# Attention score matmuls: contraction rows of the stacked Q and K operands padded to 96, and the next group's row-max matmuls re-spread over the softmax steps

A Trainium2 kernel in raw Bass, reviewed for correctness before it was run.

## The reference

~~~python
import numpy as np
import jax
import jax.numpy as jnp
def _softmax(x, axis=-1):
    return jax.nn.softmax(x, axis=axis)
def _gelu(x):
    return jax.nn.gelu(x, approximate=True)
def _silu(x):
    return jax.nn.silu(x)
def _sigmoid(x):
    return jax.nn.sigmoid(x)
def _layernorm(x, axis=-1, eps=1e-05):
    m = jnp.mean(x, axis=axis, keepdims=True)
    v = jnp.var(x, axis=axis, keepdims=True)
    return (x - m) / jnp.sqrt(v + eps)
def _scatter_add(tgt, idx, src, axis=0):
    return tgt.at[idx].add(src)
def _segment_sum(src, seg, n):
    return jax.ops.segment_sum(src, seg, n)
kernel_name = 'mk_seq_postln_d2_jaxref_r4_633cd6'
def setup_inputs(seed: int=0):
    np.random.seed(seed)
    _w = jnp.asarray
    def _L0_attn_setup():
        import jax, jax.numpy as jnp
        import numpy as np
        DELTA_SCALE = 0.99
        DELTA_MIN = 0.01
        def _scan_combine(left, right):
            a_l, u_l = left
            a_r, u_r = right
            return (a_l * a_r, a_r * u_l + u_r)
        key = jax.random.key(seed)
        ks = jax.random.split(key, 6)
        B, S, Dm, N = (8, 1024, 256, 16)
        x = jax.random.normal(ks[0], (B, S, Dm), dtype=jnp.float32)
        A = jax.random.normal(ks[1], (N,), dtype=jnp.float32) * 0.1 - 1.0
        W_b = jax.random.normal(ks[2], (N, Dm), dtype=jnp.float32) / np.sqrt(Dm)
        b_b = jnp.zeros((N,), dtype=jnp.float32)
        W_c = jax.random.normal(ks[3], (Dm, N), dtype=jnp.float32) / np.sqrt(N)
        b_c = jnp.zeros((Dm,), dtype=jnp.float32)
        D = jnp.ones((Dm,), dtype=jnp.float32)
        W_t = jax.random.normal(ks[4], (1, Dm), dtype=jnp.float32) / np.sqrt(Dm)
        b_t = jnp.zeros((1,), dtype=jnp.float32)
        W_o = jax.random.normal(ks[5], (Dm, Dm), dtype=jnp.float32) / np.sqrt(Dm)
        b_o = jnp.zeros((Dm,), dtype=jnp.float32)
        return {'x': x, 'A': A, 'W_b': W_b, 'b_b': b_b, 'W_c': W_c, 'b_c': b_c, 'D': D, 'W_t': W_t, 'b_t': b_t, 'W_o': W_o, 'b_o': b_o}
    _L0_attn_in = _L0_attn_setup()
    def _L0_ffn_setup():
        import jax, jax.numpy as jnp
        import numpy as np
        E = 8
        D = 256
        H = 512
        TOP_K = 2
        key = jax.random.key(seed)
        k_x, k_g, k_w1, k_w2 = jax.random.split(key, 4)
        B, S = (4, 512)
        inp = {'input': jax.random.normal(k_x, (B, S, D), dtype=jnp.float32), 'Wg': jax.random.normal(k_g, (D, E), dtype=jnp.float32) * 0.02, 'W1': jax.random.normal(k_w1, (E, D, H), dtype=jnp.float32) * 0.02, 'b1': jnp.zeros((E, H), dtype=jnp.float32), 'W2': jax.random.normal(k_w2, (E, H, D), dtype=jnp.float32) * 0.02, 'b2': jnp.zeros((E, D), dtype=jnp.float32)}
        return inp
    _L0_ffn_in = _L0_ffn_setup()
    def _L1_attn_setup():
        import jax, jax.numpy as jnp
        import numpy as np
        D = 256
        H = 16
        DH = D // H
        key = jax.random.key(seed)
        ks = jax.random.split(key, 7)
        s = 0.02
        return {'z': jax.random.normal(ks[0], (8, 256, D), dtype=jnp.float32), 'ln_w': jnp.ones((D,), dtype=jnp.float32), 'ln_b': jnp.zeros((D,), dtype=jnp.float32), 'W_qkv': jax.random.normal(ks[1], (D, 3 * D), dtype=jnp.float32) * s, 'b_qkv': jnp.zeros((3 * D,), dtype=jnp.float32), 'W_proj': jax.random.normal(ks[2], (D, D), dtype=jnp.float32) * s, 'b_proj': jnp.zeros((D,), dtype=jnp.float32)}
    _L1_attn_in = _L1_attn_setup()
    def _L1_ffn_setup():
        import jax, jax.numpy as jnp
        import numpy as np
        BLOCK = 16
        _GRID = jnp.array([0.0, 0.5, 1.0, 1.5, 2.0, 3.0, 4.0, 6.0], dtype=jnp.float32)
        _MID = jnp.array([0.25, 0.75, 1.25, 1.75, 2.5, 3.5, 5.0], dtype=jnp.float32)
        def fp4_quant_dequant(x):
            shape = x.shape
            xb = x.reshape(shape[:-1] + (shape[-1] // BLOCK, BLOCK))
            scale = jnp.max(jnp.abs(xb), axis=-1, keepdims=True) / 6.0
            scale = jnp.maximum(scale, jnp.float32(1e-12))
            xn = xb / scale
            idx = jnp.searchsorted(_MID, jnp.abs(xn))
            q = _GRID[idx] * jnp.sign(xn) * scale
            return q.reshape(shape)
        def fp4_linear(x, w):
            xq = fp4_quant_dequant(x)
            wq = fp4_quant_dequant(w)
            return jnp.einsum('bsk,nk->bsn', xq, wq)
        key = jax.random.key(seed)
        k1, k2, k3, k4 = jax.random.split(key, 4)
        H, I = (256, 704)
        x = jax.random.normal(k1, (4, 1024, H), dtype=jnp.float32)
        w_gate = jax.random.normal(k2, (I, H), dtype=jnp.float32) * 0.02
        w_up = jax.random.normal(k3, (I, H), dtype=jnp.float32) * 0.02
        w_down = jax.random.normal(k4, (H, I), dtype=jnp.float32) * 0.02
        return {'x': x, 'w_gate': w_gate, 'w_up': w_up, 'w_down': w_down}
    _L1_ffn_in = _L1_ffn_setup()
    _d = {'L0_attn_x': _L0_attn_in['x'], 'L0_attn_A': _L0_attn_in['A'], 'L0_attn_W_b': _L0_attn_in['W_b'], 'L0_attn_b_b': _L0_attn_in['b_b'], 'L0_attn_W_c': _L0_attn_in['W_c'], 'L0_attn_b_c': _L0_attn_in['b_c'], 'L0_attn_D': _L0_attn_in['D'], 'L0_attn_W_t': _L0_attn_in['W_t'], 'L0_attn_b_t': _L0_attn_in['b_t'], 'L0_attn_W_o': _L0_attn_in['W_o'], 'L0_attn_b_o': _L0_attn_in['b_o'], 'L0_ffn_Wg': _L0_ffn_in['Wg'], 'L0_ffn_W1': _L0_ffn_in['W1'], 'L0_ffn_b1': _L0_ffn_in['b1'], 'L0_ffn_W2': _L0_ffn_in['W2'], 'L0_ffn_b2': _L0_ffn_in['b2'], 'L1_attn_ln_w': _L1_attn_in['ln_w'], 'L1_attn_ln_b': _L1_attn_in['ln_b'], 'L1_attn_W_qkv': _L1_attn_in['W_qkv'], 'L1_attn_b_qkv': _L1_attn_in['b_qkv'], 'L1_attn_W_proj': _L1_attn_in['W_proj'], 'L1_attn_b_proj': _L1_attn_in['b_proj'], 'L1_ffn_w_gate': _L1_ffn_in['w_gate'], 'L1_ffn_w_up': _L1_ffn_in['w_up'], 'L1_ffn_w_down': _L1_ffn_in['w_down']}
    _x0 = _d['L0_attn_x']
    _d['L0_attn_x'] = jax.random.normal(jax.random.fold_in(jax.random.key(seed), 1), (4, 1024, 256), dtype=_x0.dtype)
    del _x0
    return _d
def reference(L0_attn_x, L0_attn_A, L0_attn_W_b, L0_attn_b_b, L0_attn_W_c, L0_attn_b_c, L0_attn_D, L0_attn_W_t, L0_attn_b_t, L0_attn_W_o, L0_attn_b_o, L0_ffn_Wg, L0_ffn_W1, L0_ffn_b1, L0_ffn_W2, L0_ffn_b2, L1_attn_ln_w, L1_attn_ln_b, L1_attn_W_qkv, L1_attn_b_qkv, L1_attn_W_proj, L1_attn_b_proj, L1_ffn_w_gate, L1_ffn_w_up, L1_ffn_w_down):
    def _L0_attn_ref(x, A, W_b, b_b, W_c, b_c, D, W_t, b_t, W_o, b_o):
        import jax, jax.numpy as jnp
        import numpy as np
        DELTA_SCALE = 0.99
        DELTA_MIN = 0.01
        def _scan_combine(left, right):
            a_l, u_l = left
            a_r, u_r = right
            return (a_l * a_r, a_r * u_l + u_r)
        delta = jax.nn.sigmoid(jnp.einsum('bsd,od->bso', x, W_t) + b_t)
        delta = delta * DELTA_SCALE + DELTA_MIN
        Bu = jnp.einsum('bsd,nd->bsn', x, W_b) + b_b
        A_exp = jnp.exp(A[None, None, :] * delta)
        _, h = jax.lax.associative_scan(_scan_combine, (A_exp, Bu), axis=1)
        outputs = jnp.einsum('bsn,dn->bsd', h, W_c) + b_c
        y = outputs + x * D[None, None, :]
        y = jnp.einsum('bsd,od->bso', y, W_o) + b_o
        return y
    def _L0_ffn_ref(input, Wg, W1, b1, W2, b2):
        import jax, jax.numpy as jnp
        import numpy as np
        E = 8
        D = 256
        H = 512
        TOP_K = 2
        logits = jnp.einsum('bsd,de->bse', input, Wg)
        probs = jax.nn.softmax(logits, axis=-1)
        top_vals, top_idx = jax.lax.top_k(probs, TOP_K)
        top_vals = top_vals / jnp.sum(top_vals, axis=-1, keepdims=True)
        onehot = jax.nn.one_hot(top_idx, E, dtype=input.dtype)
        mask = jnp.sum(onehot, axis=2)
        scores = jnp.sum(onehot * top_vals[..., None], axis=2)
        xm = input[None] * jnp.moveaxis(mask, -1, 0)[..., None]
        h = jnp.einsum('ebsd,edh->ebsh', xm, W1) + b1[:, None, None, :]
        h = jax.nn.relu(h)
        y = jnp.einsum('ebsh,ehd->ebsd', h, W2) + b2[:, None, None, :]
        out = jnp.sum(y * jnp.moveaxis(scores, -1, 0)[..., None], axis=0)
        return out
    def _L1_attn_ref(z, ln_w, ln_b, W_qkv, b_qkv, W_proj, b_proj):
        import jax, jax.numpy as jnp
        import numpy as np
        D = 256
        H = 16
        DH = D // H
        b, n, d = z.shape
        mu = jnp.mean(z, axis=-1, keepdims=True)
        var = jnp.var(z, axis=-1, keepdims=True)
        zn = (z - mu) / jnp.sqrt(var + 1e-05) * ln_w + ln_b
        qkv = (zn @ W_qkv + b_qkv).reshape(b, n, 3, H, DH)
        q = qkv[:, :, 0].transpose(0, 2, 1, 3)
        k = qkv[:, :, 1].transpose(0, 2, 1, 3)
        v = qkv[:, :, 2].transpose(0, 2, 1, 3)
        scale = 1.0 / jnp.sqrt(jnp.asarray(DH, dtype=z.dtype))
        scores = jnp.einsum('bhqd,bhkd->bhqk', q, k) * scale
        attn = jax.nn.softmax(scores, axis=-1)
        msa = jnp.einsum('bhqk,bhkd->bhqd', attn, v)
        msa_cat = msa.transpose(0, 2, 1, 3).reshape(b, n, d)
        out = msa_cat @ W_proj + b_proj
        return z + out
    def _L1_ffn_ref(x, w_gate, w_up, w_down):
        import jax, jax.numpy as jnp
        import numpy as np
        BLOCK = 16
        _GRID = jnp.array([0.0, 0.5, 1.0, 1.5, 2.0, 3.0, 4.0, 6.0], dtype=jnp.float32)
        _MID = jnp.array([0.25, 0.75, 1.25, 1.75, 2.5, 3.5, 5.0], dtype=jnp.float32)
        def fp4_quant_dequant(x):
            shape = x.shape
            xb = x.reshape(shape[:-1] + (shape[-1] // BLOCK, BLOCK))
            scale = jnp.max(jnp.abs(xb), axis=-1, keepdims=True) / 6.0
            scale = jnp.maximum(scale, jnp.float32(1e-12))
            xn = xb / scale
            idx = jnp.searchsorted(_MID, jnp.abs(xn))
            q = _GRID[idx] * jnp.sign(xn) * scale
            return q.reshape(shape)
        def fp4_linear(x, w):
            xq = fp4_quant_dequant(x)
            wq = fp4_quant_dequant(w)
            return jnp.einsum('bsk,nk->bsn', xq, wq)
        gate = fp4_linear(x, w_gate)
        y = fp4_linear(x, w_up)
        h = jax.nn.silu(gate) * y
        return fp4_linear(h, w_down)
    x = L0_attn_x
    x = _layernorm(x + _L0_attn_ref(x, L0_attn_A, L0_attn_W_b, L0_attn_b_b, L0_attn_W_c, L0_attn_b_c, L0_attn_D, L0_attn_W_t, L0_attn_b_t, L0_attn_W_o, L0_attn_b_o), axis=-1)
    x = _layernorm(x + _L0_ffn_ref(x, L0_ffn_Wg, L0_ffn_W1, L0_ffn_b1, L0_ffn_W2, L0_ffn_b2), axis=-1)
    x = _layernorm(x + _L1_attn_ref(x, L1_attn_ln_w, L1_attn_ln_b, L1_attn_W_qkv, L1_attn_b_qkv, L1_attn_W_proj, L1_attn_b_proj), axis=-1)
    x = _layernorm(x + _L1_ffn_ref(x, L1_ffn_w_gate, L1_ffn_w_up, L1_ffn_w_down), axis=-1)
    return x
_drawn_inputs = setup_inputs
def setup_inputs(seed=0):
    import zlib
    import numpy as np
    out = dict(_drawn_inputs(seed))
    spreads = {'L0_attn_b_b': (0.0, 0.1),
     'L0_attn_b_c': (0.0, 0.1),
     'L0_attn_D': (1.0, 0.2),
     'L0_attn_b_o': (0.0, 0.1),
     'L0_ffn_b1': (0.0, 0.357),
     'L0_ffn_b2': (0.0, 0.1),
     'L1_attn_ln_w': (1.0, 0.6),
     'L1_attn_ln_b': (0.0, 0.8),
     'L1_attn_b_qkv': (0.0, 0.494),
     'L1_attn_b_proj': (0.0, 0.286)}
    factors = {'L1_attn_W_qkv': 5.798, 'L1_attn_W_proj': 3.19}
    for name, (base, spread) in spreads.items():
        noise = np.random.default_rng([zlib.crc32(name.encode()), seed]).standard_normal(out[name].shape)
        drawn = base * np.exp(spread * noise) if base else spread * noise
        out[name] = jnp.asarray(drawn.astype(out[name].dtype))
    for name, factor in factors.items():
        out[name] = (out[name] * factor).astype(out[name].dtype)
    return out
~~~

## The kernel before

This version passed the check below.

Parts that the change does not touch are left out, as marked.

~~~python
from contextlib import ExitStack
import numpy as np
import concourse.bass as bass
from concourse import mybir
F32 = mybir.dt.float32
F32R = mybir.dt.float32r
U32 = mybir.dt.uint32
ALU = mybir.AluOpType
ACT = mybir.ActivationFunctionType
AX = mybir.AxisListType
P = 128
B, S, D = 4, 1024, 256
N = 16
TT = S // P
DC = D // P
HALF = 512
NH = S // HALF
E, HID = 8, 512
HC = HID // P
HEADS, DH = 16, 16
G = 4
NG = HEADS // G
CH = P // DH
KT = S // P
STACK = 4 * DH
KROWS = STACK + 2
I = 704
IH = I // 2
BLK = 16
IC = (I + P - 1) // P
WP = 88
WT = I // WP
LN_EPS = 1e-5
STEP = float(2 ** 22 + 16)
BIG = 3.0e38
class Flow:
    def __init__(self, sem, per):
        self.sem, self.per, self.seen = sem, per, 0
    def inc(self, ins, times=1, by=1):
        ins.then_inc(self.sem, by)
        self.seen += times * by
    def wait(self, eng, b, n):
        eng.wait_ge(self.sem, b * self.per + n)
def transformer(nc, xT, state_cols, WtT, WbT, Wc4, WoT, Dv, bo, sel, Wg, W1, b1, W2, b2, rev,
                lnw_d, lnb_d, Wqkv, bqkv_d, Wproj, bproj, w_gate, w_up, w_down, ident_d, out):
    ctx = ExitStack()
    with ctx:
        def sb(name, shape, dt=F32):
            return ctx.enter_context(nc.sbuf_tensor(name, shape, dt))
        def sem(name):
            return ctx.enter_context(nc.semaphore(name))
        ident = sb("ident", [P, P])
        ones_row = sb("ones_row", [1, P])
        Gm = sb("Gm", [P, DC, D])
        Hm = sb("Hm", [32, D])
        wg_sb = sb("wg_sb", [P, DC, E])
        b1_sb = sb("b1_sb", [P, E * HC])
        b2_sb = sb("b2_sb", [E, D])
        rev_sb = sb("rev_sb", [P, TT, E])
        lnw = sb("lnw", [P, DC])
        lnb = sb("lnb", [P, DC])
        wqkv = sb("wqkv", [P, DC, 3 * D])
        bqkv = sb("bqkv", [P, 3 * DC])
        wproj = sb("wproj", [P, DC, D])
        bproj_sb = sb("bproj_sb", [1, D])
        wgT = sb("wgT", [P, DC, I])
        wuT = sb("wuT", [P, DC, I])
        wdT = sb("wdT", [P, IC, D])
        X = sb("X", [P, TT, D])
        XT = sb("XT", [P, DC, S])
        st = sb("st", [P, TT, 6])
        mv = sb("mv", [P, TT, 2])
        ve = sb("ve", [P, TT])
        lnv = sb("lnv", [P, TT])
        y0 = sb("y0", [P, TT])
        yt = sb("yt", [P, TT])
        rstd = sb("rstd", [P, TT])
        rt = sb("rt", [P, 8, TT, E])
        r1 = sb("r1", [P, 8, TT])
        Sc = sb("Sc", [P, TT, E])
        Qs = sb("Qs", [KROWS, 2, G, S], F32R)
        Ks = sb("Ks", [KROWS, 2, G, S], F32R)
        Qh = sb("Qh", [P, DC, S], F32R)
        Kh = sb("Kh", [P, DC, S], F32R)
        Ql1 = sb("Ql1", [P, S])
        Kl1 = sb("Kl1", [P, S])
        V = sb("V", [P, KT, HEADS, 32])
        Pb = sb("Pb", [P, 2, G, HALF])
        OT = sb("OT", [P, NG, S])
        MX = sb("MX", [P, TT, G, 2])
        NM = sb("NM", [P, TT, G])
        NMs = sb("NMs", [P, TT, G, 2], F32R)
        MR = sb("MR", [2 * G, S], F32R)
        zr = sb("zr", [2, 2, 256])
        rc = sb("rc", [P, HEADS])
        R = OT[:, 0:2, :].rearrange("p g s -> p (g s)").rearrange("p (t d) -> p t d", t=TT)
        Vf = V[:, :, :, :].rearrange("p k h c -> p (k h c)")
        OTf = OT[:, :, :].rearrange("p g s -> p (g s)")
        Pf = [Pb[:, k, :, :].rearrange("p g n -> p (g n)") for k in range(2)]
        R2 = Vf[:, 0:TT * D].rearrange("p (t d) -> p t d", t=TT)
        W1r = [Pb[:, k, 0:2, :] for k in range(2)]
        W2r = [Pf[k][:, 2 * HALF:].rearrange("p (c d) -> p c d", d=D) for k in range(2)]
        HTb = [OTf[:, 2 * S:].rearrange("p (c n) -> p c n", n=HALF), Vf[:, 0:2 * S].rearrange("p (c n) -> p c n", n=HALF)]
        ST = Vf[0:E, 2 * S:3 * S]
        hst = Vf[0:32, 2 * S:3 * S]
        Ql = [OT[:, 3, :], Ql1[:, :]]
        Kl = [OT[:, 2, :], Kl1[:, :]]
        QX = Pb[:, 0, 0, :]
        ON = [Pb[:, k, 0, 0:D] for k in range(2)]
        MT = XT
        XQ = Pf[0]
        XW = Pf[1]
        SGb, Hb, qn_h, qm_h, HQ = (OTf[:, k * I:(k + 1) * I] for k in range(5))
        HT = Pf[1][:, 0:IC * P].rearrange("p (c n) -> p c n", c=IC)
        qmx = sb("qmx", [P, TT * D // BLK])
        qsc = sb("qsc", [P, TT * D // BLK])
        qin = sb("qin", [P, TT * D // BLK])
        PS = ctx.enter_context(nc.psum_tensor("PS", [P, 8, HALF], F32))
        def h_dram(name, shape):
            return nc.dram_tensor(name, shape, F32, kind="Internal").ap()
        h_all = h_dram("h_all", [B * 32, S])
        s_const = sem("s_const")
        s_pro = sem("s_pro")
        s_proA = sem("s_proA")
        s_proT = sem("s_proT")
        s_hst = sem("s_hst")
        s_wq = sem("s_wq")
        s_wtr = sem("s_wtr")
        s_wev = sem("s_wev")
        s_one = sem("s_one")
        GS = 16 * (8 * G + 1)
        UN = TT * G * 2
        flows = dict(
            xin=16 * 2, l0=TT, rcp=TT, ve=5, rs=10, xn=TT * 5, trp=4 * 2 + 4, xt=4 * 2 + 4,
            lg=1, dd=1, ee=1, sc=1, stp=1, stv=1, b2p=TT,
            wld0=E * 16, wld1=E * 16, hp=E * 8, hv=4 + E * 8, yp=E * TT, yv=(E + 1) * TT,
            qkp=8, qka=8, qkv=8, vp=TT, vv=TT, stk0=2 * GS, stk1=2 * GS, mrow=16 * G * NG,
            ap=UN * NG, mx=UN * NG, nms=NG, mtp=NG * 2, mtv=NG * 2,
            bp=32 * NG, ex=32 * NG, pv=16 * NG, ov=2 * NG,
            op=TT, on=TT, mp=TT, mt=TT, pr=TT, rr=TT,
            xq=1, gup=TT, sg=TT, hh=TT, hq=TT, htp=TT, htv=TT, dp=TT, dr=TT,
            outd=16, chain=0,
        )
        F = {k: Flow(sem("f_" + k), v) for k, v in flows.items()}
        CHAIN = 159
        F["chain"].per = CHAIN
        spare = {k: sem("s_held_" + k) for k in ("sp", "pool", "act", "dve")}
        def hold(eng, name):
            eng.sem_inc(spare[name], 1)
        block = ctx.enter_context(nc.Block())
        xT_all = Qh[:, :, :].bitcast(F32)
        hh_sb = OTf[:, 0:S]
        aa = OTf[:, 2 * S + HALF:3 * S + HALF]
        bu = Vf[:, 3 * S:4 * S]
        wt_sb = Vf[:, 0:64].rearrange("p (c n) -> p c n", c=DC)
        wb_sb = Vf[:, 64:128].rearrange("p (c n) -> p c n", c=DC)
        wc_sb = Vf[:, 128:192].rearrange("p (c n) -> p c n", c=DC)
        wo_sb = Vf[:, 192:192 + 2 * D].rearrange("p (c n) -> p c n", c=DC)
        cols = sb("cols", [P, 7])
        bo_sb = sb("bo_sb", [1, D])
        sel_sb = sb("sel_sb", [1, 32])
        WN = [Pf[0][0:WP, :].rearrange("p (t k) -> p t k", t=WT),
              Pf[1][0:WP, :].rearrange("p (t k) -> p t k", t=WT),
              OTf[:, S:S + DC * I].rearrange("p (t k) -> p t k", t=DC)]
        WQ1 = Vf[:, S:3 * S]
        WQ2 = XT[:, :, :].rearrange("p c s -> p (c s)")
        turns = []
        for w, wT in enumerate((wgT, wuT)):
            for c in range(DC):
                for a in range(2):
                    turns.append(([(0, P, q * WP, WN[w][:, 4 * a + q, c * P:(c + 1) * P], WP) for q in range(4)],
                                  wT[:, c, a * IH:(a + 1) * IH], P, IH))
        for c in range(IC):
            k = min(P, I - c * P)
            turns.append(([(0, k, q * P, WN[2][:, q, c * P:c * P + k], P) for q in range(DC)], wdT[0:k, c, :], k, D))
        N_CONST = 16 * 22
        PRO_END = 130
        @block.sync
        def _(sp):
            def load(dst, src):
                sp.dma_start(dst, src).then_inc(s_const, 16)
            load(wt_sb, WtT.rearrange("(c p) n -> p c n", p=P))
            load(wb_sb, WbT.rearrange("(c p) n -> p c n", p=P))
            load(wc_sb, Wc4.rearrange("(c p) n -> p c n", p=P))
            load(wo_sb, WoT.rearrange("(c p) n -> p c n", p=P))
            load(cols[:, 0:4], state_cols)
            load(cols[:, 4:6], Dv)
            load(bo_sb[:, :], bo)
            load(sel_sb[:, :], sel)
            load(ident[:, :], ident_d)
            load(wg_sb[:, :, :], Wg.rearrange("(c p) n -> p c n", p=P))
            load(b1_sb[:, :], b1)
            load(b2_sb[:, :], b2)
            load(rev_sb[:, :, :], rev.rearrange("p (t e) -> p t e", t=TT))
            load(lnw[:, :], lnw_d)
            load(lnb[:, :], lnb_d)
            load(wqkv[:, :, :], Wqkv.rearrange("(c p) n -> p c n", p=P))
            load(bqkv[:, :], bqkv_d)
            load(wproj[:, :, :], Wproj.rearrange("(c p) n -> p c n", p=P))
            load(bproj_sb[:, :], bproj)
            load(WN[0], w_gate.rearrange("(t p) k -> p t k", p=WP))
            load(WN[1], w_up.rearrange("(t p) k -> p t k", p=WP))
            load(WN[2], w_down.rearrange("(t p) k -> p t k", p=P))
            for b in range(B):
                if b:
                    sp.wait_ge(s_proT, 1 + 2 * b)
                sp.dma_start(xT_all, xT.rearrange("(c p) s -> p c s", p=P)[:, :, b * S:(b + 1) * S]
                             ).then_inc(s_wq, 16)
            sp.wait_ge(s_one, 2)
            for k in range(2):
                for j in range(G):
                    for h in range(S // 256):
                        sp.dma_start(Ks[STACK:KROWS, k, j, h * 256:(h + 1) * 256].bitcast(F32), zr[:, 1, :]
                                     ).then_inc(s_one, 16)
            sp.wait_ge(s_pro, 100)
            sp.dma_start(h_all, hh_sb).then_inc(s_hst, 16)
            sp.wait_ge(s_hst, 16)
            sp.wait_ge(s_wev, len(turns))
            with sp.Fori(0, B) as b:
                f = F["xin"]
                f.inc(sp.dma_start(XT[:, :, :], xT.rearrange("(c p) s -> p c s", p=P)[:, :, bass.ds(b * S, S)]), by=16)
                f.inc(sp.dma_start(hst, h_all[bass.ds(b * 32, 32), :]), by=16)
                for e in range(E):
                    k = e % 2
                    if e >= 2:
                        F["yp"].wait(sp, b, (e - 1) * TT)
                    F[f"wld{k}"].inc(sp.dma_start(W1r[k], W1[e].rearrange("(c p) n -> p c n", p=P)), by=16)
                    F[f"wld{k}"].inc(sp.dma_start(W2r[k], W2[e].rearrange("(c p) n -> p c n", p=P)), by=16)
                F["qkv"].wait(sp, b, 8)
                for g in range(NG):
                    k = g % 2
                    if g >= 2:
                        F["pv"].wait(sp, b, 16 * (g - 1))
                    for j in range(G):
                        h = G * g + j
                        c, r = h // CH, (h % CH) * DH
                        qh, kh = Qh[r:r + DH, c, :].bitcast(F32), Kh[r:r + DH, c, :].bitcast(F32)
                        ql, kl = Ql[c][r:r + DH, :], Kl[c][r:r + DH, :]
                        for row, (qp, kp) in enumerate(((qh, kh), (ql, kh), (qh, kl), (ql, kl))):
                            for dst, src in ((Qs, qp), (Ks, kp)):
                                F[f"stk{k}"].inc(sp.dma_start(dst[row * DH:(row + 1) * DH, k, j, :].bitcast(F32), src), by=16)
                    F[f"stk{k}"].inc(sp.dma_start(
                        Qs[STACK:KROWS, k, :, :].rearrange("p g (h n) -> p (g h) n", n=256).bitcast(F32),
                        zr[:, 0:1, :].to_broadcast([2, G * S // 256, 256])), by=16)
                F["dr"].wait(sp, b, TT)
                F["xn"].wait(sp, b, 5 * TT)
                F["outd"].inc(sp.dma_start(out.rearrange("(n p) d -> p n d", p=P)[:, bass.ds(b * TT, TT), :],
                                           X[:, :, :]), by=16)
                F["outd"].wait(sp, b, 16)
                hold(sp, "sp")
        @block.gpsimd
        def _(pool):
            pool.memset(zr[:, 0, :], 0.0).then_inc(s_one, 1)
            pool.memset(zr[:, 1, :], 1.0).then_inc(s_one, 1)
            with pool.Fori(0, B) as b:
                for g in range(NG):
                    F["mtv"].wait(pool, b, 2 * g + 2)
                    F["ap"].wait(pool, b, UN * (g + 1))
                    hold(pool, "pool")
                    for j in range(G):
                        F["mrow"].inc(pool.dma_start(Qs[STACK:KROWS, g % 2, j, :].bitcast(F32), MR[2 * j:2 * j + 2, :].bitcast(F32)), by=16)
            pool.wait_ge(s_one, 2 + 16 * 2 * G * (S // 256))
        @block.scalar
        def _(act):
            act.preload_act_table_set("natural_log_exp_and_others")
            act.wait_ge(s_const, N_CONST)
            act.wait_ge(s_proT, 1 + 2 * B)
            act.wait_ge(s_pro, 2)
            act.activation(aa.rearrange('p (h n) -> p h n', h=NH), PS[:, 0:2, :], ACT.Exp, scale=-1.0, bias=cols[:, 6:7]).then_inc(s_proA, 1)
            act.activation(bu.rearrange('p (h n) -> p h n', h=NH), PS[:, 2:4, :], ACT.Identity, bias=cols[:, 2:3]).then_inc(s_proA, 1)
            act.wait_ge(s_pro, 90)
            act.activation(aa[:, :], aa[:, :], ACT.Exp, scale=cols[:, 0:1]).then_inc(s_proA, 1)
            for n, (_, dst, rows, width) in enumerate(turns):
                act.wait_ge(s_wtr, n + 1)
                act.activation(dst, PS[0:rows, n % 2, 0:width], ACT.Copy).then_inc(s_wev, 1)
            def evac_o(n):
                g, qh = n // 2, n % 2
                F["pv"].wait(act, b, 16 * g + KT * (qh + 1))
                F["ov"].inc(act.activation(OT[:, g, qh * HALF:(qh + 1) * HALF], PS[:, 6 + qh, :], ACT.Copy))
            with act.Fori(0, B) as b:
                def ln_root(i):
                    F["ve"].wait(act, b, i + 1)
                    F["rs"].inc(act.activation(lnv[:, :], ve[:, :], ACT.Ln))
                    F["rs"].wait(act, b, 2 * i + 1)
                    F["rs"].inc(act.activation(y0[:, :], lnv[:, :], ACT.Exp, scale=-0.5))
                def turned(base, scale=None):
                    for u in range(4):
                        c, th = u // 2, u % 2
                        F["trp"].wait(act, b, base + u + 1)
                        dst = XT[:, c, th * HALF:(th + 1) * HALF]
                        if scale is None:
                            ins = act.activation(dst, PS[:, u, :], ACT.Copy)
                        else:
                            ins = act.activation(dst, PS[:, u, :], ACT.Identity, scale=lnw[:, c:c + 1],
                                                 bias=lnb[:, c:c + 1])
                        F["xt"].inc(ins)
                for t in range(TT):
                    F["l0"].wait(act, b, t + 1)
                    F["rcp"].inc(act.activation(R[:, t, :], PS[:, t % 4, 0:D], ACT.Copy))
                ln_root(0)
                turned(0)
                F["dd"].wait(act, b, 1)
                F["ee"].inc(act.activation(r1[:, 5, :], r1[:, 4, :], ACT.Exp))
                F["stp"].wait(act, b, 1)
                F["stv"].inc(act.activation(ST, PS[0:E, 4:6, :], ACT.Copy))
                act.sem_inc(F["hv"].sem, 4)
                F["hv"].seen += 4
                with act.Fori(0, E) as e:
                    for u in range(8):
                        hf, hc = u // HC, u % HC
                        act.wait_ge(F["hp"].sem, b * F["hp"].per + e * 8 + (u + 1))
                        hold(act, "act")
                        F["hv"].inc(act.activation(HTb[hf][:, hc, :], PS[:, u % 4, :], ACT.Relu,
                                                   bias=b1_sb[:, bass.ds(e * HC + hc, 1)]),
                                    times=E)
                ln_root(1)
                ln_root(2)
                turned(4, scale=True)
                for u in range(8):
                    F["qkp"].wait(act, b, u + 1)
                    c, th = (u % 4) // 2, u % 2
                    dst = (Qh if u < 4 else Kh)[:, c, th * HALF:(th + 1) * HALF]
                    F["qka"].inc(act.activation(dst, PS[:, u % 4, :], ACT.Identity,
                                                bias=bqkv[:, (u // 4) * DC + c:(u // 4) * DC + c + 1]))
                for t in range(TT):
                    F["vp"].wait(act, b, t + 1)
                    F["vv"].inc(act.activation(V[:, t, :, 0:DH], PS[:, 4 + t % 2, 0:D].rearrange("p (h d) -> p h d", d=DH),
                                               ACT.Copy))
                for g in range(NG):
                    for s in range(16):
                        for pr in range(2):
                            n = 32 * g + 2 * s + pr
                            F["bp"].wait(act, b, n + 1)
                            if n >= 4:
                                F["pv"].wait(act, b, (n - 4) // 2 + 1)
                            F["ex"].inc(act.activation(Pb[:, s % 2, 2 * pr:2 * pr + 2, :],
                                                       PS[:, 2 * pr:2 * pr + 2, :], ACT.Exp, scale=0.25))
                        m = 16 * g + s
                        if s in (1,) and g > 0:
                            evac_o(2 * g - 1)
                        if s == 9:
                            evac_o(2 * g)
                evac_o(2 * NG - 1)
                for t in range(TT):
                    F["mp"].wait(act, b, t + 1)
                    for c in range(DC):
                        ins = act.activation(MT[:, c, t * P:(t + 1) * P], PS[:, 4 + t % 2, c * P:(c + 1) * P],
                                             ACT.Identity, bias=bqkv[:, 2 * DC + c:2 * DC + c + 1])
                    F["mt"].inc(ins)
                ln_root(3)
                turned(8)
                act.preload_act_table_set("silu_and_others")
# ... lines 353 to 370 left out
        def _(pe):
# ... lines 372 to 390 left out
            with pe.Fori(0, B) as b:
                def turn(src, base, wait):
                    for u in range(4):
                        c, th = u // 2, u % 2
                        for q in range(4):
                            t = 4 * th + q
                            if c == 0 and wait is not None:
                                F["xn"].wait(pe, b, wait + t + 1)
                            ins = pe.transpose(PS[:, u, q * P:(q + 1) * P], src[:, t, c * P:(c + 1) * P], ident[:, :])
# ... lines 400 to 418 left out
                F["stp"].inc(ins)
                F["stv"].wait(pe, b, 1)
                for t in range(TT):
                    if t >= 2:
                        F["yv"].wait(pe, b, t - 1)
                    F["b2p"].inc(pe.matmul(PS[:, 6 + t % 2, 0:D], ST[:, t * P:(t + 1) * P], b2_sb[:, :],
                                           start=True, stop=True))
                with pe.Fori(0, E // 2) as j:
                    for k in range(2):
                        pe.wait_ge(F[f"wld{k}"].sem, b * F["wld0"].per + (j * 32 + 32))
                        for u in range(8):
                            hf, hc = u // HC, u % HC
                            pe.wait_ge(F["hv"].sem, b * F["hv"].per + (j * 16 + (k * 8 + u + 1)))
                            for c in range(DC):
                                ins = pe.matmul(PS[:, u % 4, :], W1r[k][:, c, hc * P:(hc + 1) * P],
                                                XT[:, c, hf * HALF:(hf + 1) * HALF], start=(c == 0), stop=(c == DC - 1))
                            F["hp"].inc(ins, times=E // 2)
                        for t in range(TT):
                            pe.wait_ge(F["hv"].sem, b * F["hv"].per + (j * 16 + (k * 8 + 4 + (4 if t < 4 else 8))))
                            pe.wait_ge(F["yv"].sem, b * F["yv"].per + (j * 16 + (TT + k * 8 + t - 3)))
                            for hc in range(HC):
                                ins = pe.matmul(PS[:, 4 + t % 4, 0:D], HTb[t // 4][:, hc, (t % 4) * P:(t % 4 + 1) * P],
                                                W2r[k][:, hc, :], start=(hc == 0), stop=(hc == HC - 1))
                            F["yp"].inc(ins, times=E // 2)
                turn(R, 4, 2 * TT)
                F["xt"].wait(pe, b, 8)
                for u in range(8):
                    c, th = (u % 4) // 2, u % 2
                    if u >= 4:
                        F["qkv"].wait(pe, b, u - 3)
                    for kc in range(DC):
                        ins = pe.matmul(PS[:, u % 4, :], wqkv[:, kc, (u // 4) * D + c * P:(u // 4) * D + (c + 1) * P],
                                        XT[:, kc, th * HALF:(th + 1) * HALF], start=(kc == 0), stop=(kc == DC - 1))
                    F["qkp"].inc(ins)
                for t in range(TT):
                    if t >= 2:
                        F["vv"].wait(pe, b, t - 1)
                    for kc in range(DC):
                        ins = pe.matmul(PS[:, 4 + t % 2, 0:D], XT[:, kc, t * P:(t + 1) * P], wqkv[:, kc, 2 * D:3 * D],
                                        start=(kc == 0), stop=(kc == DC - 1))
                    F["vp"].inc(ins)
                def score_max(g, u):
                    j, r = u // (2 * TT), u % (2 * TT)
                    t, kh = r // 2, r % 2
                    if u == 0:
                        F[f"stk{g % 2}"].wait(pe, b, (g // 2 + 1) * GS)
                        if g == 0:
                            F["vv"].wait(pe, b, TT)
                        else:
                            F["mtv"].wait(pe, b, 2 * g)
                    n = UN * g + u
                    if u >= 2:
                        F["mx"].wait(pe, b, n - 1)
                    F["ap"].inc(pe.matmul(PS[:, 4 + u % 2, :], Qs[:, g % 2, j, t * P:(t + 1) * P],
                                          Ks[:, g % 2, j, kh * HALF:(kh + 1) * HALF], start=True, stop=True))
                def turn_max(g):
                    F["nms"].wait(pe, b, g + 1)
                    for th in range(NH):
                        for q in range(4):
                            t = 4 * th + q
                            ins = pe.transpose(PS[0:2 * G, 4 + th, q * P:(q + 1) * P],
                                               NMs[:, t, :, :].rearrange("p g a -> p (g a)").bitcast(F32), ident[:, :])
                        F["mtp"].inc(ins)
                def weigh(g, s):
                    qh, kt = s // KT, s % KT
                    bank = 6 + qh
                    if kt == 0 and g > 0:
                        F["ov"].wait(pe, b, 2 * (g - 1) + qh + 1)
                    F["ex"].wait(pe, b, 32 * g + 2 * s + 2)
                    for j in range(G):
                        ins = pe.matmul(PS[32 * j:32 * j + 32, bank, :], V[:, kt, G * g + j, :], Pb[:, s % 2, j, :],
                                        start=(kt == 0), stop=(kt == KT - 1), skip_group_check=True)
                    F["pv"].inc(ins)
                for u in range(UN):
                    score_max(0, u)
                turn_max(0)
                for g in range(NG):
                    F["mrow"].wait(pe, b, 16 * G * (g + 1))
                    un = 0
                    for s in range(16):
                        qh, kt = s // KT, s % KT
                        for pr in range(2):
                            n = 32 * g + 2 * s + pr
                            if n >= 2:
                                F["ex"].wait(pe, b, n - 1)
                            for a in range(2):
                                j = 2 * pr + a
                                ins = pe.matmul(PS[:, j, :], Ks[:, g % 2, j, kt * P:(kt + 1) * P],
                                                Qs[:, g % 2, j, qh * HALF:(qh + 1) * HALF], start=True, stop=True)
                            F["bp"].inc(ins)
                            if g + 1 < NG and s >= 4:
                                for _ in range(4 - pr):
                                    if un < UN:
                                        score_max(g + 1, un)
                                        un += 1
                                        if un == UN:
                                            turn_late = s
                        if g + 1 < NG and un == UN and s == turn_late + 1:
                            turn_max(g + 1)
                        if s:
                            weigh(g, s - 1)
                    weigh(g, 15)
                F["ov"].wait(pe, b, 2 * NG)
                def heads_turn(t):
                    if t >= 2:
                        F["on"].wait(pe, b, t - 1)
                    for g in range(NG):
                        ins = pe.transpose(PS[:, t % 2, g * P:(g + 1) * P], OT[:, g, t * P:(t + 1) * P], ident[:, :])
                    F["op"].inc(ins)
                heads_turn(0)
                for t in range(TT):
                    if t + 1 < TT:
                        heads_turn(t + 1)
                    F["on"].wait(pe, b, t + 1)
                    if t >= 2:
                        F["mt"].wait(pe, b, t - 1)
                    for c in range(DC):
                        ins = pe.transpose(PS[:, 4 + t % 2, c * P:(c + 1) * P], ON[t % 2][:, c * P:(c + 1) * P], ident[:, :])
                    F["mp"].inc(ins)
                    F["mt"].wait(pe, b, t + 1)
                    if t >= 2:
                        F["rr"].wait(pe, b, t - 1)
                    o = PS[:, 2 + t % 2, 0:D]
                    for c in range(DC):
                        pe.matmul(o, MT[:, c, t * P:(t + 1) * P], wproj[:, c, :], start=(c == 0), stop=False)
                    F["pr"].inc(pe.matmul(o, ones_row[:, :], bproj_sb[:, :], start=False, stop=True))
                F["xq"].wait(pe, b, 1)
                XQv = XQ.rearrange("p (t d) -> p t d", t=TT)
                turn(XQv, 8, None)
                F["xt"].wait(pe, b, 12)
                def gate_up(t):
                    if t:
                        F["hh"].wait(pe, b, t)
                    for w, wT in enumerate((wgT, wuT)):
                        for a in range(2):
                            for c in range(DC):
                                ins = pe.matmul(PS[:, 2 * w + a, 0:IH], XT[:, c, t * P:(t + 1) * P],
                                                wT[:, c, a * IH:(a + 1) * IH], start=(c == 0), stop=(c == DC - 1))
                    F["gup"].inc(ins)
                gate_up(0)
                for t in range(TT):
                    if t + 1 < TT:
                        gate_up(t + 1)
                    F["hq"].wait(pe, b, t + 1)
                    if t:
                        F["htv"].wait(pe, b, t)
                    for c in range(IC):
                        k = min(P, I - c * P)
                        ins = pe.transpose(PS[0:k, 4 + c // 4, (c % 4) * P:(c % 4 + 1) * P], HQ[:, c * P:c * P + k], ident[:, :])
                    F["htp"].inc(ins)
                    F["htv"].wait(pe, b, t + 1)
                    if t >= 2:
                        F["dr"].wait(pe, b, t - 1)
                    for c in range(IC):
                        k = min(P, I - c * P)
                        ins = pe.matmul(PS[:, 6 + t % 2, 0:D], HT[0:k, c, :], wdT[0:k, c, :],
                                        start=(c == 0), stop=(c == IC - 1))
                    F["dp"].inc(ins)
        @block.vector
        def _(dve):
            cnt = [0]
            def pro(ins):
                cnt[0] += 1
                ins.then_inc(s_pro, 1)
                dve.wait_ge(s_pro, cnt[0])
            def pad_to(n):
                assert cnt[0] <= n, cnt
                if cnt[0] < n:
                    dve.sem_inc(s_pro, n - cnt[0])
                    cnt[0] = n
            dve.wait_ge(s_const, N_CONST)
            pro(dve.memset(ones_row[:, :], 1.0))
            pro(dve.tensor_scalar(cols[:, 6:7], cols[:, 1:2], -1.0, None, ALU.mult))
            for c in range(DC):
                pro(dve.tensor_scalar(Gm[:, c, :], wo_sb[:, c, :], cols[:, 4 + c:5 + c], None, ALU.mult))
                pro(dve.tensor_tensor(Gm[:, c, c * P:(c + 1) * P], Gm[:, c, c * P:(c + 1) * P], ident[:, :], ALU.add))
            dve.wait_ge(s_proT, 1)
            pro(dve.tensor_copy(Hm[:, :], PS[0:32, 7, 0:D]))
            dve.wait_ge(s_proA, 1)
            pro(dve.tensor_scalar(aa[:, :], aa[:, :], 1.0, None, ALU.add))
            pro(dve.reciprocal(aa[:, :], aa[:, :]))
            pro(dve.tensor_scalar(aa[:, :], aa[:, :], 0.99, 0.01, ALU.mult, ALU.add))
# ... lines 601 to 619 left out
            for w in range(3):
                parts, n = (WP, WT * D) if w < 2 else (P, DC * I)
                flat = WN[w].rearrange("p t k -> p (t k)")
                for ins in quant(flat, parts, n, flat, WQ1[0:parts, 0:n], WQ2[0:parts, 0:n]):
                    pro(ins)
            pad_to(PRO_END)
            with dve.Fori(0, B) as b:
# ... lines 627 to 657 left out
                for k in range(2):
                    L = a(0) if k == 0 else a(3)
# ... lines 660 to 690 left out
                for u in range(8):
                    c, th = (u % 4) // 2, u % 2
                    F["qka"].wait(dve, b, u + 1)
                    hi, lo = ((Qh, Ql) if u < 4 else (Kh, Kl))
                    link(dve.tensor_scalar(QX, PS[:, u % 4, :], bqkv[:, (u // 4) * DC + c:(u // 4) * DC + c + 1],
                                           None, ALU.add))
                    sl = slice(th * HALF, (th + 1) * HALF)
                    F["qkv"].inc(dve.tensor_tensor(lo[c][:, sl], QX, hi[:, c, sl].bitcast(F32), ALU.subtract))
                    F["qkv"].wait(dve, b, u + 1)
                for g in range(NG):
                    for u in range(UN):
                        j, r = u // (2 * TT), u % (2 * TT)
# ... lines 703 to 709 left out
                    for th in range(NH):
                        F["mtp"].wait(dve, b, 2 * g + th + 1)
                        if g and th == 0:
                            F["mrow"].wait(dve, b, 16 * G * g)
                        F["mtv"].inc(dve.tensor_copy(MR[:, th * HALF:(th + 1) * HALF], PS[0:2 * G, 4 + th, :]))
                def proj_add(t):
                    F["pr"].wait(dve, b, t + 1)
                    F["rr"].inc(dve.scalar_tensor_tensor(R2[:, t, :], X[:, t, :], 2.0, PS[:, 2 + t % 2, 0:D],
                                                         ALU.mult, ALU.add))
# ... lines 719 to 739 left out
                for q, ins in enumerate(quant(Xf, P, n, XQ, XW, XQ)):
                    if q < 9:
                        link(ins)
                    else:
                        F["xq"].inc(ins)
                for t in range(TT):
# ... lines 746 to 749 left out
                    for q, ins in enumerate(quant(Hb, P, I, HQ, qn_h, qm_h)):
                        if q < 9:
                            link(ins)
                            if q == 8 and t:
                                F["htp"].wait(dve, b, t)
                        else:
                            F["hq"].inc(ins)
                    if t:
# ... lines 758 to 765 left out
def kernel(L0_attn_x, L0_attn_A, L0_attn_W_b, L0_attn_b_b, L0_attn_W_c, L0_attn_b_c, L0_attn_D, L0_attn_W_t,
# ... lines 767 to 774 left out
    pad = lambda a: np.tile(np.concatenate([np.broadcast_to(f(a), (N,)), zeros(N)]), B)
    first = np.tile(np.concatenate([zeros(N), np.ones(N, np.float32)]), B)
    arrays = dict(
# ... lines 778 to 791 left out
        rev=np.tile(np.arange(E, 0, -1, dtype=np.float32), (P, TT)),
# ... lines 793 to 805 left out
    handles = {k: nc.dram_tensor(k, v.shape, F32, kind="ExternalInput").ap() for k, v in arrays.items()}
    out = nc.dram_tensor("out", (B * S, D), F32, kind="ExternalOutput").ap()
# ... lines 808 to 811 left out
~~~

## The change

The stacked fp32r operands `Qs` and `Ks` grow from 66 to 96 partitions, so that each score matmul contracts over a whole number of 32-row groups. The Pool engine zeroes partitions 64 to 95 of both once, before the batch loop, and the two live rows at 64 and 65 keep their DMA writers under the name `MROWS`. The row-max matmuls of group g+1 are also issued more evenly between the softmax steps of group g. For group 0 they start at step 0, because group 1's stacks need no earlier group to finish.

~~~diff
--- before.py
+++ after.py
@@ -22,9 +22,10 @@
 NG = HEADS // G
 CH = P // DH
 KT = S // P
 STACK = 4 * DH
-KROWS = STACK + 2
+MROWS = STACK + 2
+KROWS = 96
 I = 704
 IH = I // 2
 BLK = 16
 IC = (I + P - 1) // P
@@ -205,13 +206,13 @@
                 if b:
                     sp.wait_ge(s_proT, 1 + 2 * b)
                 sp.dma_start(xT_all, xT.rearrange("(c p) s -> p c s", p=P)[:, :, b * S:(b + 1) * S]
                              ).then_inc(s_wq, 16)
-            sp.wait_ge(s_one, 2)
+            sp.wait_ge(s_one, 4)
             for k in range(2):
                 for j in range(G):
                     for h in range(S // 256):
-                        sp.dma_start(Ks[STACK:KROWS, k, j, h * 256:(h + 1) * 256].bitcast(F32), zr[:, 1, :]
+                        sp.dma_start(Ks[STACK:MROWS, k, j, h * 256:(h + 1) * 256].bitcast(F32), zr[:, 1, :]
                                      ).then_inc(s_one, 16)
             sp.wait_ge(s_pro, 100)
             sp.dma_start(h_all, hh_sb).then_inc(s_hst, 16)
             sp.wait_ge(s_hst, 16)
@@ -239,9 +240,9 @@
                         for row, (qp, kp) in enumerate(((qh, kh), (ql, kh), (qh, kl), (ql, kl))):
                             for dst, src in ((Qs, qp), (Ks, kp)):
                                 F[f"stk{k}"].inc(sp.dma_start(dst[row * DH:(row + 1) * DH, k, j, :].bitcast(F32), src), by=16)
                     F[f"stk{k}"].inc(sp.dma_start(
-                        Qs[STACK:KROWS, k, :, :].rearrange("p g (h n) -> p (g h) n", n=256).bitcast(F32),
+                        Qs[STACK:MROWS, k, :, :].rearrange("p g (h n) -> p (g h) n", n=256).bitcast(F32),
                         zr[:, 0:1, :].to_broadcast([2, G * S // 256, 256])), by=16)
                 F["dr"].wait(sp, b, TT)
                 F["xn"].wait(sp, b, 5 * TT)
                 F["outd"].inc(sp.dma_start(out.rearrange("(n p) d -> p n d", p=P)[:, bass.ds(b * TT, TT), :],
@@ -251,16 +252,18 @@
         @block.gpsimd
         def _(pool):
             pool.memset(zr[:, 0, :], 0.0).then_inc(s_one, 1)
             pool.memset(zr[:, 1, :], 1.0).then_inc(s_one, 1)
+            for t in (Qs, Ks):
+                pool.memset(t[STACK:KROWS, :, :, :].rearrange("p k g s -> p (k g s)").bitcast(F32), 0.0).then_inc(s_one, 1)
             with pool.Fori(0, B) as b:
                 for g in range(NG):
                     F["mtv"].wait(pool, b, 2 * g + 2)
                     F["ap"].wait(pool, b, UN * (g + 1))
                     hold(pool, "pool")
                     for j in range(G):
-                        F["mrow"].inc(pool.dma_start(Qs[STACK:KROWS, g % 2, j, :].bitcast(F32), MR[2 * j:2 * j + 2, :].bitcast(F32)), by=16)
-            pool.wait_ge(s_one, 2 + 16 * 2 * G * (S // 256))
+                        F["mrow"].inc(pool.dma_start(Qs[STACK:MROWS, g % 2, j, :].bitcast(F32), MR[2 * j:2 * j + 2, :].bitcast(F32)), by=16)
+            pool.wait_ge(s_one, 4 + 16 * 2 * G * (S // 256))
         @block.scalar
         def _(act):
             act.preload_act_table_set("natural_log_exp_and_others")
             act.wait_ge(s_const, N_CONST)
@@ -505,10 +508,10 @@
                                 j = 2 * pr + a
                                 ins = pe.matmul(PS[:, j, :], Ks[:, g % 2, j, kt * P:(kt + 1) * P],
                                                 Qs[:, g % 2, j, qh * HALF:(qh + 1) * HALF], start=True, stop=True)
                             F["bp"].inc(ins)
-                            if g + 1 < NG and s >= 4:
-                                for _ in range(4 - pr):
+                            if g + 1 < NG and (g == 0 or s >= 3):
+                                for _ in range((2 + pr) if g == 0 else 3):
                                     if un < UN:
                                         score_max(g + 1, un)
                                         un += 1
                                         if un == UN:
~~~

## The check

The check is the build for the chip, then a run in the instruction-level simulator with its race detector on. The run must end, and the outputs must be finite and agree with the reference within bounds. The ways it can end:

A. it passes
B. a data race: two accesses to the same memory (SBUF, PSUM or DRAM) that nothing orders, a PSUM bank conflict among them
C. a semaphore race: a wait that different increments can meet, or an increment or clear that is not ordered with a wait and can change what the wait sees
D. deadlock or hang: instructions wait on each other for ever, whether the build finds the cycle, the simulator stops, or the run times out
E. NaN or inf turns up in an output or on the way
F. wrong values: finite, but they differ from the reference by more than the check allows
G. a read of memory that was never written or still holds another tile's data, or an access out of bounds
H. the build refuses the kernel: no space, an operand or instruction that the hardware rules do not allow, or a check of the builder such as low-precision accumulation
I. the chip stops the program with an error

## The review, before the run

**Initialisation of the padding.** The new rows are read by both `score_max` and the `bp` matmuls through `Qs[:, ...]` and `Ks[:, ...]`. The memset covers `t[STACK:KROWS, :, :, :]`, which is partitions 64..95 and all 2·4·1024 columns of both tensors. Stack DMAs write rows 0..63 only, and every other writer uses `STACK:MROWS`. Rows 66..95 therefore stay 0 on both sides and add exactly 0 to each product. No unwritten byte is read.

**Memset against later writers.** SP now waits `s_one >= 4` before its first `Ks[STACK:MROWS...]` DMA. At that point only the four Pool memsets can have incremented `s_one`, so the wait means all four. SP's zero-row DMA into `Qs` comes later in SP order. Pool's own `mrow` DMA does not wait on its memset directly. It waits on `mtv`, which follows `mtp`, `nms`, `mx`, `ap` and `stk0`, and `stk0` was issued by SP after its wait.

**Memset against PE.** `score_max(g, 0)` waits `stk{g % 2}`, whose DMAs SP issues after `s_one >= 4`. That covers groups 0 and 1, hence both buffers.

**Count of `s_one`.** There are 4 memsets and 2·4·4 = 32 DMAs of 16, which makes 516. Pool's final wait is `4 + 16 * 2 * G * (S // 256)` = 516. The PE prologue is not shown. If it holds its own wait on the old total 514, that wait has become inexact. The ones rows had the same readers before, and the visible waits were all updated.

**Space and shape.** Fewer than 128 partitions still reserve the column bytes everywhere, so 66 to 96 rows costs no SBUF. Partition start 64 with 32 rows is an ordinary engine operand. K = 96 is an ordinary contraction size for the array.

**New schedule, group 0.** It issues 2 + 3 = 5 per step. After s = 11, 60 are issued. Step 12 issues the last 4, so `turn_late` = 12 and `turn_max(1)` runs at s = 13.

**New schedule, groups 1 and 2.** They issue 6 per step from s = 3. After s = 12, 60 are issued. Step 13 finishes at 64 in its second half, so `turn_max` runs at s = 14. All 64 units and the turn fit within 16 steps in every group. The stale `turn_late` from the group before is guarded by `un == UN`.

**Banks 4 and 5.** Units 0 and 1 of the next group follow the wait `mtv >= 2g`, so the previous turn has been evacuated. Later units wait `mx >= n - 1`, which is the reader of the same bank two units back. Scores use banks 0..3 and `weigh` uses 6..7, so the earlier start meets no other user.

**Deadlock.** At g = 0, s = 0, PE needs `stk1 >= GS`. SP issues group 1 with no `pv` wait, since `g >= 2` is false. At g = 1, s = 3, PE needs the second load of `stk0`, which waits `pv >= 16`. PE finished that before entering g = 1. DVE needs `ap`, `mtp` and, for `MR`, the previous group's `mrow`, which is already required before the group's scores start. ACT's `bp` and `pv` waits are unchanged.

**Overwrite of `Qs` rows 64..65.** Pool waits `ap >= UN * (g + 1)` before replacing the zeros with the maxima, so the earlier issue cannot be caught by it.

**Least trust.** The memset `t[STACK:KROWS, ...].bitcast(F32)` makes a compute engine write plain fp32 into tensors that PE reads as fp32r. Until now only DMAs wrote them. A build rule demanding fp32r-rounded producers would refuse it. Nothing shown states such a rule, and zero needs no rounding.

A 70%, B 4%, C 6%, D 4%, E 1%, F 2%, G 2%, H 10%, I 1%

Forecast: A

## The result

The version passed the check.

## Which parts matter

Each of these was run through the same check:

- the change without its part at lines 209 to 209 (from `sp.wait_ge(s_one, 2)`) of the kernel before: failed with a data race ("RaceCondition: Single-core race (core 0) / WRITE(Ks) without proper synchronization with prior op WRITE(Ks) which is Pool instruction #8, but this WRITE is only synchronized with Pool instructions through #6. The current op is SDMA packets on HWDGE queue of SP (qSPDynamicHW) engines 0,1 (#26 on engine 0). / Prior Instruction I-334 :  PL Memset out=[dt.float32@Ks_set+524288:[[8192, 32], [1, 8192]]] mode=Const constant=0  update:S[s_one]++1")
- the change without its part at lines 213 to 213 (from `sp.dma_start(Ks[STACK:KROWS, k, j, h * 256:(h + 1) * 256].bitcast(F32)`) of the kernel before: was refused by the build ("AssertionError: in_.size() = 512, out.size() = 8192 in_.shape = (2, 256), out.shape = (32, 256) /   line 811, in kernel: transformer(nc, out=out, **handles) /   line 179, in transformer: @block.sync")
- the change without its part at lines 261 to 510 (from `F["mrow"].inc(pool.dma_start(Qs[STACK:KROWS, g % 2, j, :].bitcast(F32)`) of the kernel before: was refused by the build ("AssertionError: in_.size() = 2048, out.size() = 32768 in_.shape = (2, 1024), out.shape = (32, 1024) /   line 811, in kernel: transformer(nc, out=out, **handles) /   line 252, in transformer: @block.gpsimd")

## Why

The change adds one new writer, two Pool memsets over partitions 64 to 95 of `Qs` and `Ks`. It also widens every score matmul's contraction to those rows and moves the row-max matmuls in PE's order. Each part needed something to hold.

**Memset before the ones rows.** Pool zeroes `t[STACK:KROWS, ...]` of `Ks`, and SP then copies ones into `Ks[STACK:MROWS, ...]`, so partitions 64 and 65 are written twice. The order is `sp.wait_ge(s_one, 4)`. Before SP's first copy into those rows, the visible incrementers of `s_one` are the four Pool memsets, so a count of 4 means all four are done.

The run that kept the old `sp.wait_ge(s_one, 2)` failed with a race on `Ks`. The SP write was "only synchronized with Pool instructions through #6", while the memset was Pool instruction #8. The old value is therefore not enough, and since the `Ks` memset is the fourth increment, 4 is the lowest count that includes it.

The same report prints the memset as `Ks_set+524288:[[8192, 32], [1, 8192]]`. An offset of 524288 is 64 rows of 8192, so it covers partitions 64 to 95 and whole rows.

**Memset before the other writers and PE.** SP's zero copy into `Qs[STACK:MROWS, k, :, :]` and all its stack copies come after that wait in SP's order. PE's first read of each buffer waits on `stk{g % 2}`, which those copies increment. Pool's `mrow` copy waits for `ap`, which PE can raise only after that.

**Two meanings of one constant.** `KROWS` used to mean both the operand height and the end of the two live rows. It is now 96, and the live end is `MROWS` = 66. A DMA destination left at `KROWS` names 32 rows for a two-row source. The runs without the `MROWS` edit at the ones copy and at the `mrow` copy were both refused by the build, with out shapes (32, 256) and (32, 1024). The third such site, the zero copy into `Qs`, was not run by itself.

**Numbers.** Rows 66 to 95 are zero on both operands, so they add exactly 0. Zeroing only one operand would leave those rows of the other unwritten, and the score matmuls' read of them would be a read of memory that was never written. That slip was not run.

**Issue counts.** Each next group has UN = 64 units. While g = 0, PE issues 2 + 3 per step, reaches 60 after s = 11 and 64 in s = 12, so `turn_max(1)` comes at s = 13. While g is 1 or 2, PE issues 6 per step from s = 3, reaches 60 after s = 12 and 64 in s = 13, so the turn comes at s = 14. A rate that ended in s = 15 would skip the turn, and PE would then wait for `mrow` for ever; that was not run.

**Early start.** At g = 0, s = 0 PE may wait for `stk1`. SP issues those copies without a `pv` wait, since `g >= 2` is false for g = 1. Group 2's copies do wait for `pv` at 16, a count PE completes with its last `weigh` of g = 0, so a start at s = 0 of g = 1 would have PE wait for copies issued only then. Banks 4 and 5 are guarded by `mtv` for the first two units and by `mx` after that.

**Not settled.** The part at lines 261 to 510 was removed as a whole and failed on its DMA shape, so the new issue schedule and Pool's final wait of 516 were not tested separately. No run removed the memsets. What PE waits for in its left-out prologue is not visible.

## On a chip

The pass says nothing about whether 96 contraction rows or the new spread of row-max matmuls is faster on a chip, and nothing shown measures that. The Trainium skill's page "PSUM — Partial Sum Buffer" says two engines on one bank and quadrant at once raise an error; in the code, PE's waits on `mtv` and on `mx` (the increment of `mx` is in lines left out) are what keeps its earlier-issued writes to banks 4 and 5 apart from the Vector engine's reads.

## The review in hindsight

The forecast was right. The deciding step was "only the four Pool memsets can have incremented `s_one`, so the wait means all four". The pass with the race detector on agrees with it, and the run with the old wait of 2 raced on the `Ks` memset and SP's write, the pair that wait orders.

The review named the float32r memset through a bitcast as the place of least trust. The build took it, so that doubt is closed. Besides the wait, the runs showed another edge: DMA destinations that had to move from `KROWS` to `MROWS`, two of the three being tried. The review dealt with them in one clause, "every other writer uses `STACK:MROWS`". That is correct, but it did not say that a missed one would stop the build on element counts. The schedule counts, 12 then 13 for group 0 and 13 then 14 for the later groups, agree with the code.

## What to carry to other kernels

When an initialising write is added ahead of a DMA into the same rows, raise the waiting count to cover the new increments, and check that no other increment of that semaphore can meet the new count first. The run that kept the old count raced. When a constant that meant both a tensor's height and the end of its live rows is split in two, go through each slice that used it. Two missed slices were each refused by the build here, because source and destination sizes no longer agreed.
